# A change to a kernel

A Trainium2 kernel in Tile for eight cores. Each change is traced through the code before it is run; then its result is given, and at the end why.

## The inputs

From the reference program:

~~~python
kernel_name = 'mk_flamingo_gated_d1_seqx_r8_03339c'
~~~

The reference program's inputs, by name, type and shape, before any split over the cores:

~~~text
x: bfloat16 [4, 256, 128]
ctx_768: bfloat16 [4, 512, 96]
g_xattn: bfloat16 [1]
g_ffn: bfloat16 [1]
L0_xattn_Wq: bfloat16 [128, 128]
L0_xattn_bq: bfloat16 [128]
L0_xattn_Wk: bfloat16 [96, 128]
L0_xattn_bk: bfloat16 [128]
L0_xattn_Wv: bfloat16 [96, 128]
L0_xattn_bv: bfloat16 [128]
L0_ffn_norm1_w: bfloat16 [128]
L0_ffn_norm2_w: bfloat16 [128]
L0_ffn_wq: bfloat16 [128, 128]
L0_ffn_wk: bfloat16 [128, 128]
L0_ffn_wv: bfloat16 [128, 128]
L0_ffn_wo: bfloat16 [128, 128]
L0_ffn_router_w: bfloat16 [128, 8]
L0_ffn_sh_gate: bfloat16 [128, 256]
L0_ffn_sh_up: bfloat16 [128, 256]
L0_ffn_sh_down: bfloat16 [256, 128]
L0_ffn_e_gate: bfloat16 [8, 128, 256]
L0_ffn_e_up: bfloat16 [8, 128, 256]
L0_ffn_e_down: bfloat16 [8, 256, 128]
~~~

## The kernel

This version passes the check below.

~~~python
import concourse.bass as bass
from concourse import mybir
from concourse.masks import make_identity
BF = mybir.dt.bfloat16
F32 = mybir.dt.float32
ALU = mybir.AluOpType
ACTF = mybir.ActivationFunctionType
AX = mybir.AxisListType
LNEXP = "natural_log_exp_and_others"
SILU = "silu_and_others"
def input_shard_spec():
    pair = ("core_a", "core_b")
    return {"x": (pair, None, None), "ctx_768": (pair, None, None)}
def kernel(tc, ins, outs):
    nc = tc.nc
    out = outs[0]
    x, ctx = ins["x"], ins["ctx_768"]
    W = {k[3:]: v for k, v in ins.items() if k.startswith("L0_")}
    with tc.sbuf_pool(name="sb", bufs=1) as sb, tc.psum_pool(name="ps", bufs=8) as ps:
        def psum(shape, dt=F32):
            return ps.tile(shape, dt, name="pst", tag="ps")
        def T(shape, dt, name):
            return sb.tile(shape, dt, name=name)
        def load(name, shape, src, eng=nc.sync):
            t = T(shape, BF, name)
            eng.dma_start(out=t[:], in_=src)
            return t
        def col(name, w, eng=nc.sync):
            return load(name, [128, 1], w.rearrange("(p o) -> p o", o=1), eng)
        def row(w):
            return w.rearrange("(o p) -> o p", o=1)
        xs = load("xs", [128, 2, 128], x.rearrange("o (t p) d -> p (o t) d", p=128))
        cs = load("cs", [128, 4, 96], ctx.rearrange("o (t p) d -> p (o t) d", p=128), nc.scalar)
        Wk = load("Wk", [96, 128], W["xattn_Wk"][:, :], nc.scalar)
        Wq = load("Wq", [128, 128], W["xattn_Wq"][:, :])
        Wv = load("Wv", [96, 128], W["xattn_Wv"][:, :], nc.scalar)
        bq = col("bq", W["xattn_bq"])
        bk = col("bk", W["xattn_bk"])
        nc.scalar.preload_act_table_set(LNEXP)
        ident = T([128, 128], BF, "ident")
        make_identity(nc, ident[:])
        bv = load("bv", [1, 128], row(W["xattn_bv"]), nc.gpsimd)
        gx = load("gx", [128, 1], row(ins["g_xattn"]).to_broadcast([128, 1]), nc.gpsimd)
        gf = load("gf", [128, 1], row(ins["g_ffn"]).to_broadcast([128, 1]), nc.gpsimd)
        n1 = col("n1", W["ffn_norm1_w"], nc.gpsimd)
        n2 = col("n2", W["ffn_norm2_w"], nc.gpsimd)
        wq = load("wq", [128, 128], W["ffn_wq"][:, :])
        wk = load("wk", [128, 128], W["ffn_wk"][:, :])
        wv = load("wv", [128, 128], W["ffn_wv"][:, :])
        wo = load("wo", [128, 128], W["ffn_wo"][:, :])
        rw = load("rw", [128, 8], W["ffn_router_w"][:, :])
        shg = load("shg", [128, 256], W["ffn_sh_gate"][:, :])
        shu = load("shu", [128, 256], W["ffn_sh_up"][:, :])
        eg = load("eg", [128, 8, 256], W["ffn_e_gate"].rearrange("e p f -> p e f"))
        eu = load("eu", [128, 8, 256], W["ffn_e_up"].rearrange("e p f -> p e f"))
        shd = load("shd", [128, 2, 128], W["ffn_sh_down"].rearrange("(c p) d -> p c d", p=128))
        ed = load("ed", [128, 8, 2, 128], W["ffn_e_down"].rearrange("e (c p) d -> p e c d", p=128))
        ones = T([1, 128], BF, "ones")
        nc.vector.memset(ones[:], 1.0)
        vx = T([128, 4, 129], BF, "vx")
        nc.vector.memset(vx[:, :, 128:129], 1.0)
        vs = T([128, 2, 16, 9], BF, "vs")
        nc.vector.memset(vs[:, :, :, 8:9], 1.0)
        eps5 = T([128, 1], F32, "eps5")
        nc.vector.memset(eps5[:], 1e-5)
        eps11 = T([128, 1], F32, "eps11")
        nc.vector.memset(eps11[:], 1e-11)
        eps6 = T([128, 1], F32, "eps6")
        nc.vector.memset(eps6[:], 1e-6)
        wqm = T([128, 4, 136], BF, "wqm")
        nc.vector.memset(wqm[:], 0.0)
        half = nc.partition_id() % 2
        ctp = psum([96, 4, 128], BF)
        for c in range(4):
            nc.tensor.transpose(ctp[:, c, :], cs[:, c, :], ident[:])
        cT = T([96, 512], BF, "cT")
        nc.vector.tensor_copy(cT[:], ctp[:].rearrange("p c k -> p (c k)"))
        kp = psum([128, 512])
        nc.tensor.matmul(kp[:], Wk[:], cT[:], start=True, stop=True)
        kT = T([128, 512], BF, "kT")
        nc.scalar.activation(kT[:], kp[:], ACTF.Identity, bias=bk[:])
        last_exp = [None]
        def rstd(name, src, bias, n, scale=1.0):
            a = T([128, n], F32, name + "_l")
            nc.scalar.activation(a[:], src, ACTF.Ln, bias=bias[:], scale=scale)
            r = T([128, n], F32, name)
            last_exp[0] = nc.scalar.activation(r[:], a[:], ACTF.Exp, scale=-0.5)
            return r
        st = T([128, 2, 6], F32, "st")
        mv = T([128, 2, 2], F32, "mv")
        for t in range(2):
            nc.vector.bn_stats(st[:, t, :], xs[:, t, :])
        for t in range(2):
            nc.vector.bn_aggr(mv[:, t, :], st[:, t, :])
        r1 = rstd("r1", mv[:, :, 1], eps5, 2)
        xn = T([128, 2, 128], BF, "xn")
        xtp = psum([128, 2, 128], BF)
        for t in range(2):
            nc.vector.tensor_scalar(xn[:, t, :], xs[:, t, :], mv[:, t, 0:1], r1[:, t:t + 1], ALU.subtract, ALU.mult)
            nc.tensor.transpose(xtp[:, t, :], xn[:, t, :], ident[:])
        xnT = T([128, 256], BF, "xnT")
        nc.vector.tensor_copy(xnT[:], xtp[:].rearrange("p t k -> p (t k)"))
        qp = psum([128, 256])
        nc.tensor.matmul(qp[:], Wq[:], xnT[:], start=True, stop=True)
        qT = T([128, 256], BF, "qT")
        nc.vector.tensor_scalar(qT[:], qp[:], bq[:], 128.0 ** -0.5, ALU.add, ALU.mult)
        def tanh_col(name, g):
            a = T([128, 1], F32, name + "_e")
            nc.scalar.activation(a[:], g[:], ACTF.Exp, scale=2.0)
            b = T([128, 1], F32, name + "_p")
            nc.vector.tensor_scalar(b[:], a[:], 1.0, None, ALU.add)
            c = T([128, 1], F32, name + "_r")
            nc.vector.reciprocal(c[:], b[:])
            d = T([128, 1], F32, name)
            nc.vector.tensor_scalar(d[:], c[:], -2.0, 1.0, ALU.mult, ALU.add)
            return d
        tgx = tanh_col("tgx", gx)
        vp = psum([128, 4, 128])
        for c in range(4):
            nc.tensor.matmul(vp[:, c, :], cT[:, c * 128:(c + 1) * 128], Wv[:], start=True, stop=False)
            nc.tensor.matmul(vp[:, c, :], ones[:], bv[:], start=False, stop=True)
        nc.vector.tensor_scalar(vx[:, :, 0:128], vp[:], tgx[:], None, ALU.mult)
        PT = T([128, 4, 256], BF, "PT")
        for cc in range(2):
            s = psum([128, 2, 256])
            for c in range(2):
                nc.tensor.matmul(s[:, c, :], kT[:, (2 * cc + c) * 128:(2 * cc + c + 1) * 128], qT[:], start=True, stop=True)
            nc.scalar.activation(PT[:, 2 * cc:2 * cc + 2, :], s[:], ACTF.Exp)
        x2 = T([128, 2, 128], F32, "x2")
        os_ = [psum([128, 129]) for t in range(2)]
        for cc in range(2):
            for t in range(2):
                for c in (2 * cc, 2 * cc + 1):
                    nc.tensor.matmul(os_[t][:], PT[:, c, t * 128:(t + 1) * 128], vx[:, c, :], start=c == 0, stop=c == 3)
        st2 = T([128, 2, 6], F32, "st2")
        mv2 = T([128, 2, 2], F32, "mv2")
        for t in range(2):
            rs = T([128, 1], F32, f"rs{t}")
            nc.vector.reciprocal(rs[:], os_[t][:, 128:129])
            nc.vector.scalar_tensor_tensor(x2[:, t, :], os_[t][:, 0:128], rs[:], xs[:, t, :], ALU.mult, ALU.add)
        for t in range(2):
            nc.vector.bn_stats(st2[:, t, :], x2[:, t, :])
        for t in range(2):
            nc.vector.bn_aggr(mv2[:, t, :], st2[:, t, :])
        r23 = rstd("r23", mv2[:, :, 1], eps11, 2, scale=1.0 + 1e-6)
        h = T([128, 2, 128], BF, "h")
        hT = T([128, 256], BF, "hT")
        for t in range(2):
            nc.vector.tensor_scalar(h[:, t, :], x2[:, t, :], mv2[:, t, 0:1], r23[:, t:t + 1], ALU.subtract, ALU.mult)
            htp = psum([128, 128], BF)
            nc.tensor.transpose(htp[:], h[:, t, :], ident[:])
            if t == 0:
                nc.scalar.copy(hT[:, 0:128], htp[:])
            else:
                nc.vector.tensor_copy(hT[:, 128:256], htp[:])
        n1f = T([128, 1], F32, "n1f")
        nc.vector.tensor_copy(n1f[:], n1[:])
        n1q = T([128, 1], F32, "n1q")
        nc.vector.tensor_scalar(n1q[:], n1[:], 8.0 ** -0.5, None, ALU.mult)
        wqd = wqm[:].rearrange("p i r -> p (i r)")[:, 0:512].rearrange("p (i c) -> p i c", i=4)
        for i in range(4):
            nc.gpsimd.tensor_scalar(wqd[:, i, :].rearrange("p (j r) -> p j r", r=32)[:, :, 8 * i:8 * i + 8],
                                    wq[:].rearrange("p (j r) -> p j r", r=32)[:, :, 8 * i:8 * i + 8], n1q[:], None, ALU.mult)
        wks = T([128, 128], BF, "wks")
        nc.gpsimd.tensor_scalar(wks[:], wk[:], n1f[:], None, ALU.mult)
        wvs = T([128, 128], BF, "wvs")
        nc.gpsimd.tensor_scalar(wvs[:], wv[:], n1f[:], None, ALU.mult)
        kps = psum([128, 256])
        nc.tensor.matmul(kps[:], wks[:], hT[:], start=True, stop=True)
        qps = psum([128, 4, 128])
        for i in range(4):
            nc.tensor.matmul(qps[:, i, :], wqd[:, i, :], hT[:, bass.ds(half * 128, 128)], start=True, stop=True)
        vps = psum([128, 2, 128])
        for c in range(2):
            nc.tensor.matmul(vps[:, c, :], hT[:, c * 128:(c + 1) * 128], wvs[:], start=True, stop=True)
        kt = T([128, 256], BF, "kt")
        nc.scalar.copy(kt[:], kps[:])
        qt = T([128, 512], BF, "qt")
        nc.vector.tensor_copy(qt[:], qps[:].rearrange("p i q -> p (i q)"))
        nc.vector.tensor_copy(vs[:, :, :, 0:8], vps[:].rearrange("p c (h d) -> p c h d", d=8))
        pt = T([128, 4, 2, 4, 128], BF, "pt")
        for j in range(4):
            for c in range(2):
                s = psum([128, 512])
                nc.tensor.matmul(s[:], kt[32 * j:32 * j + 32, c * 128:(c + 1) * 128], qt[32 * j:32 * j + 32, :], start=True, stop=True)
                nc.scalar.activation(pt[:, j, c].rearrange("p i q -> p (i q)"), s[:], ACTF.Exp)
        cx = T([128, 16, 8], BF, "cx")
        cxT = [T([64, 128], BF, f"cxT{i}") for i in range(2)]
        wo2 = T([64, 128], BF, "wo2")
        nc.gpsimd.dma_start(out=wo2[:], in_=W["ffn_wo"][64:128, :])
        for hf in range(2):
            o = psum([128, 8, 9])
            for j in (2 * hf, 2 * hf + 1):
                for i in range(4):
                    for c in range(2):
                        hd = 4 * j + i
                        nc.tensor.matmul(o[:, hd - 8 * hf, :], pt[:, j, c, i, :], vs[:, c, hd, :], start=c == 0, stop=c == 1)
            rz = T([128, 8, 1], F32, f"rz{hf}")
            nc.vector.reciprocal(rz[:], o[:, :, 8:9])
            nc.vector.tensor_mul(cx[:, 8 * hf:8 * hf + 8, :], o[:, :, 0:8], rz[:].to_broadcast([128, 8, 8]))
            cxp = psum([64, 128], BF)
            nc.tensor.transpose(cxp[:], cx[:, 8 * hf:8 * hf + 8, :].rearrange("p h d -> p (h d)"), ident[:])
            nc.vector.tensor_copy(cxT[hf][:], cxp[:])
        wop = psum([128, 128])
        nc.tensor.matmul(wop[:], cxT[0][:], wo[0:64, :], start=True, stop=False)
        nc.tensor.matmul(wop[:], cxT[1][:], wo2[:], start=False, stop=True)
        tgf = tanh_col("tgf", gf)
        r2 = rstd("r2", mv2[:, :, 1], eps5, 2)
        x2o = T([128, 128], F32, "x2o")
        nc.gpsimd.tensor_copy(x2o[:], x2[:].rearrange("p t d -> p (t d)")[:, bass.ds(half * 128, 128)])
        mo = T([128, 2], F32, "mo")
        nc.gpsimd.tensor_copy(mo[:], mv2[:].rearrange("p t d -> p (t d)")[:, bass.ds(half * 2, 2)])
        ro = T([128, 1], F32, "ro")
        nc.gpsimd.tensor_copy(ro[:], r2[:, bass.ds(half, 1)])
        Xo = T([128, 128], F32, "Xo")
        nc.gpsimd.tensor_scalar(Xo[:], x2o[:], mo[:, 0:1], ro[:], ALU.subtract, ALU.mult)
        n2f = T([128, 1], F32, "n2f")
        nc.vector.tensor_copy(n2f[:], n2[:])
        X2 = T([128, 128], F32, "X2")
        nc.vector.tensor_add(X2[:], wop[:], Xo[:])
        sq = T([128, 128], F32, "sq")
        msq = T([128, 1], F32, "msq")
        nc.vector.scalar_tensor_tensor(sq[:], X2[:], 1.0, X2[:], ALU.mult, ALU.mult, accum_out=msq[:])
        r4 = rstd("r4", msq[:], eps6, 1, scale=1.0 / 128)
        with tc.issue_after(last_exp[0].ins):
            nc.scalar.preload_act_table_set(SILU)
        h2 = T([128, 128], BF, "h2")
        nc.vector.tensor_scalar(h2[:], X2[:], r4[:], None, ALU.mult)
        h2p = psum([128, 128], BF)
        nc.tensor.transpose(h2p[:], h2[:], ident[:])
        h2T = T([128, 128], BF, "h2T")
        nc.vector.tensor_scalar(h2T[:], h2p[:], n2f[:], None, ALU.mult)
        units = [(0,), (1, 2), (3, 4), (5, 6), (7, 8)]
        sgs, hds = {}, {}
        def wt(kind, e):
            if e == 0:
                return (shg[:], shu[:], shd[:])[kind]
            return (eg[:, e - 1, :], eu[:, e - 1, :], ed[:, e - 1])[kind]
        def gate_up(u):
            es = units[u]
            n = len(es)
            gp = psum([128, n, 2, 128])
            for k, e in enumerate(es):
                for c in range(2):
                    nc.tensor.matmul(gp[:, k, c, :], wt(0, e)[:, c * 128:(c + 1) * 128], h2T[:], start=True, stop=True)
            sg = T([128, n, 2, 128], BF, f"sg{u}")
            nc.scalar.activation(sg[:], gp[:], ACTF.Silu)
            up = psum([128, n, 2, 128])
            for k, e in enumerate(es):
                for c in range(2):
                    nc.tensor.matmul(up[:, k, c, :], wt(1, e)[:, c * 128:(c + 1) * 128], h2T[:], start=True, stop=True)
            hd = T([128, n, 2, 128], BF, f"hd{u}")
            nc.vector.tensor_mul(hd[:], up[:], sg[:])
            hds[u] = hd
        gate_up(0)
        lp = psum([128, 8])
        nc.tensor.matmul(lp[:], h2T[:], rw[:], start=True, stop=True)
        top = T([128, 8], F32, "top")
        nc.vector.max(top[:], lp[:])
        hm = T([128, 1], F32, "hm")
        nc.vector.tensor_scalar(hm[:], top[:, 0:1], -0.5, None, ALU.mult)
        th = T([128, 8], F32, "th")
        nc.scalar.activation(th[:], lp[:], ACTF.Tanh, bias=hm[:], scale=0.5)
        mk = T([128, 8], F32, "mk")
        nc.vector.tensor_scalar(mk[:], lp[:], top[:, 1:2], 0.5, ALU.is_ge, ALU.mult)
        gate_up(1)
        den = T([128, 8], F32, "den")
        nc.vector.tensor_scalar(den[:], th[:], -1.0, 1.0, ALU.mult, ALU.add)
        rden = T([128, 8], F32, "rden")
        nc.vector.reciprocal(rden[:], den[:])
        ex = T([128, 8], F32, "ex")
        Z = T([128, 1], F32, "Z")
        nc.vector.scalar_tensor_tensor(ex[:], th[:], 1.0, rden[:], ALU.add, ALU.mult, accum_out=Z[:])
        rZ = T([128, 1], F32, "rZ")
        nc.vector.reciprocal(rZ[:], Z[:])
        pm = T([128, 8], F32, "pm")
        hs = T([128, 1], F32, "hs")
        nc.vector.scalar_tensor_tensor(pm[:], ex[:], 1.0, mk[:], ALU.mult, ALU.mult, accum_out=hs[:])
        nb = T([128, 1], F32, "nb")
        nc.vector.tensor_scalar(nb[:], hs[:], rZ[:], -1.0, ALU.mult, ALU.mult)
        tw = T([128, 8], F32, "tw")
        nc.scalar.activation(tw[:], ex[:], ACTF.Tanh, bias=nb[:], scale=rZ[:])
        comb = T([128, 8], F32, "comb")
        nc.vector.scalar_tensor_tensor(comb[:], tw[:], 1.0, mk[:], ALU.add, ALU.mult)
        acc0 = T([128, 128], F32, "acc0")
        nc.vector.scalar_tensor_tensor(acc0[:], X2[:], tgf[:], x2o[:], ALU.mult, ALU.add)
        fin = psum([128, 128])
        for c in range(2):
            nc.tensor.matmul(fin[:], hds[0][:, 0, c, :], shd[:, c, :], start=c == 0, stop=False)
        for u in range(1, 5):
            if u < 4:
                gate_up(u + 1)
            es = units[u]
            yp = psum([128, 2, 128])
            for k, e in enumerate(es):
                for c in range(2):
                    nc.tensor.matmul(yp[:, k, :], hds[u][:, k, c, :], wt(2, e)[:, c, :], start=c == 0, stop=c == 1)
            if u < 4:
                ty = T([128, 2, 128], BF, f"ty{u}")
                for k, e in enumerate(es):
                    nc.scalar.activation(ty[:, k, :], yp[:, k, :], ACTF.Copy, scale=comb[:, e - 1:e])
                for k, e in enumerate(es):
                    nc.tensor.matmul(fin[:], ident[:], ty[:, k, :], start=False, stop=(u == 3 and k == 1))
            else:
                y7 = T([128, 128], F32, "y7")
                nc.vector.scalar_tensor_tensor(y7[:], yp[:, 0, :], comb[:, 6:7], y6[:], ALU.mult, ALU.add)
                y8 = T([128, 128], F32, "y8")
                nc.vector.scalar_tensor_tensor(y8[:], yp[:, 1, :], comb[:, 7:8], y7[:], ALU.mult, ALU.add)
            if u == 3:
                y6 = T([128, 128], F32, "y6")
                nc.vector.tensor_copy(y6[:], fin[:])
        res = T([128, 128], BF, "res")
        nc.vector.scalar_tensor_tensor(res[:], y8[:], tgf[:], acc0[:], ALU.mult, ALU.add)
        every = T([128, 8, 128], BF, "every")
        with tc.collective(replica_groups=[list(range(8))], shared_outs=[every[:]], sems=1) as cc:
            (recv,) = cc.sems
            cc.remote_dma_broadcast_einops(every[:], res[:], remote_sem=recv, repeat="R p f -> S p R f")
            cc.wait_inc(recv, 16, acquire=[every[:]])
        nc.sync.dma_start(out=out.rearrange("b (t p) d -> p (b t) d", p=128), in_=every[:])
~~~

## The check

Each version is built for the chip and then run in the instruction-level simulator with its race detector on. The run must end, and the outputs must be finite and agree with the reference within bounds. A version can fail by a data race, a semaphore race, a deadlock, NaN or inf, wrong values, a read of memory that it has not written, or a refusal by the build. The simulator fills memory that was never written with NaN and refuses most reads of bytes that still belong to an earlier tile. Tile gives a tile its slot at its first write; tiles of one tag take their slots in the order in which the code first writes them, while other ready work may be reordered; a deadlock over slots is found when the kernel is built.

## Change 1, to the kernel above

~~~diff
--- before.py
+++ after.py
@@ -8,6 +8,8 @@
 AX = mybir.AxisListType
 LNEXP = "natural_log_exp_and_others"
 SILU = "silu_and_others"
+Z_LO, Z_HI = 1e-24, 1e30
+NEED = 18 * 1024
 def input_shard_spec():
     pair = ("core_a", "core_b")
     return {"x": (pair, None, None), "ctx_768": (pair, None, None)}
@@ -120,39 +122,6 @@
             nc.tensor.matmul(vp[:, c, :], cT[:, c * 128:(c + 1) * 128], Wv[:], start=True, stop=False)
             nc.tensor.matmul(vp[:, c, :], ones[:], bv[:], start=False, stop=True)
         nc.vector.tensor_scalar(vx[:, :, 0:128], vp[:], tgx[:], None, ALU.mult)
-        PT = T([128, 4, 256], BF, "PT")
-        for cc in range(2):
-            s = psum([128, 2, 256])
-            for c in range(2):
-                nc.tensor.matmul(s[:, c, :], kT[:, (2 * cc + c) * 128:(2 * cc + c + 1) * 128], qT[:], start=True, stop=True)
-            nc.scalar.activation(PT[:, 2 * cc:2 * cc + 2, :], s[:], ACTF.Exp)
-        x2 = T([128, 2, 128], F32, "x2")
-        os_ = [psum([128, 129]) for t in range(2)]
-        for cc in range(2):
-            for t in range(2):
-                for c in (2 * cc, 2 * cc + 1):
-                    nc.tensor.matmul(os_[t][:], PT[:, c, t * 128:(t + 1) * 128], vx[:, c, :], start=c == 0, stop=c == 3)
-        st2 = T([128, 2, 6], F32, "st2")
-        mv2 = T([128, 2, 2], F32, "mv2")
-        for t in range(2):
-            rs = T([128, 1], F32, f"rs{t}")
-            nc.vector.reciprocal(rs[:], os_[t][:, 128:129])
-            nc.vector.scalar_tensor_tensor(x2[:, t, :], os_[t][:, 0:128], rs[:], xs[:, t, :], ALU.mult, ALU.add)
-        for t in range(2):
-            nc.vector.bn_stats(st2[:, t, :], x2[:, t, :])
-        for t in range(2):
-            nc.vector.bn_aggr(mv2[:, t, :], st2[:, t, :])
-        r23 = rstd("r23", mv2[:, :, 1], eps11, 2, scale=1.0 + 1e-6)
-        h = T([128, 2, 128], BF, "h")
-        hT = T([128, 256], BF, "hT")
-        for t in range(2):
-            nc.vector.tensor_scalar(h[:, t, :], x2[:, t, :], mv2[:, t, 0:1], r23[:, t:t + 1], ALU.subtract, ALU.mult)
-            htp = psum([128, 128], BF)
-            nc.tensor.transpose(htp[:], h[:, t, :], ident[:])
-            if t == 0:
-                nc.scalar.copy(hT[:, 0:128], htp[:])
-            else:
-                nc.vector.tensor_copy(hT[:, 128:256], htp[:])
         n1f = T([128, 1], F32, "n1f")
         nc.vector.tensor_copy(n1f[:], n1[:])
         n1q = T([128, 1], F32, "n1q")
@@ -165,155 +134,243 @@
         nc.gpsimd.tensor_scalar(wks[:], wk[:], n1f[:], None, ALU.mult)
         wvs = T([128, 128], BF, "wvs")
         nc.gpsimd.tensor_scalar(wvs[:], wv[:], n1f[:], None, ALU.mult)
-        kps = psum([128, 256])
-        nc.tensor.matmul(kps[:], wks[:], hT[:], start=True, stop=True)
-        qps = psum([128, 4, 128])
-        for i in range(4):
-            nc.tensor.matmul(qps[:, i, :], wqd[:, i, :], hT[:, bass.ds(half * 128, 128)], start=True, stop=True)
-        vps = psum([128, 2, 128])
-        for c in range(2):
-            nc.tensor.matmul(vps[:, c, :], hT[:, c * 128:(c + 1) * 128], wvs[:], start=True, stop=True)
-        kt = T([128, 256], BF, "kt")
-        nc.scalar.copy(kt[:], kps[:])
-        qt = T([128, 512], BF, "qt")
-        nc.vector.tensor_copy(qt[:], qps[:].rearrange("p i q -> p (i q)"))
-        nc.vector.tensor_copy(vs[:, :, :, 0:8], vps[:].rearrange("p c (h d) -> p c h d", d=8))
-        pt = T([128, 4, 2, 4, 128], BF, "pt")
-        for j in range(4):
-            for c in range(2):
-                s = psum([128, 512])
-                nc.tensor.matmul(s[:], kt[32 * j:32 * j + 32, c * 128:(c + 1) * 128], qt[32 * j:32 * j + 32, :], start=True, stop=True)
-                nc.scalar.activation(pt[:, j, c].rearrange("p i q -> p (i q)"), s[:], ACTF.Exp)
-        cx = T([128, 16, 8], BF, "cx")
-        cxT = [T([64, 128], BF, f"cxT{i}") for i in range(2)]
-        wo2 = T([64, 128], BF, "wo2")
-        nc.gpsimd.dma_start(out=wo2[:], in_=W["ffn_wo"][64:128, :])
-        for hf in range(2):
-            o = psum([128, 8, 9])
-            for j in (2 * hf, 2 * hf + 1):
-                for i in range(4):
-                    for c in range(2):
-                        hd = 4 * j + i
-                        nc.tensor.matmul(o[:, hd - 8 * hf, :], pt[:, j, c, i, :], vs[:, c, hd, :], start=c == 0, stop=c == 1)
-            rz = T([128, 8, 1], F32, f"rz{hf}")
-            nc.vector.reciprocal(rz[:], o[:, :, 8:9])
-            nc.vector.tensor_mul(cx[:, 8 * hf:8 * hf + 8, :], o[:, :, 0:8], rz[:].to_broadcast([128, 8, 8]))
-            cxp = psum([64, 128], BF)
-            nc.tensor.transpose(cxp[:], cx[:, 8 * hf:8 * hf + 8, :].rearrange("p h d -> p (h d)"), ident[:])
-            nc.vector.tensor_copy(cxT[hf][:], cxp[:])
-        wop = psum([128, 128])
-        nc.tensor.matmul(wop[:], cxT[0][:], wo[0:64, :], start=True, stop=False)
-        nc.tensor.matmul(wop[:], cxT[1][:], wo2[:], start=False, stop=True)
+        wo2 = load("wo2", [64, 128], W["ffn_wo"][64:128, :], nc.gpsimd)
         tgf = tanh_col("tgf", gf)
-        r2 = rstd("r2", mv2[:, :, 1], eps5, 2)
-        x2o = T([128, 128], F32, "x2o")
-        nc.gpsimd.tensor_copy(x2o[:], x2[:].rearrange("p t d -> p (t d)")[:, bass.ds(half * 128, 128)])
-        mo = T([128, 2], F32, "mo")
-        nc.gpsimd.tensor_copy(mo[:], mv2[:].rearrange("p t d -> p (t d)")[:, bass.ds(half * 2, 2)])
-        ro = T([128, 1], F32, "ro")
-        nc.gpsimd.tensor_copy(ro[:], r2[:, bass.ds(half, 1)])
-        Xo = T([128, 128], F32, "Xo")
-        nc.gpsimd.tensor_scalar(Xo[:], x2o[:], mo[:, 0:1], ro[:], ALU.subtract, ALU.mult)
         n2f = T([128, 1], F32, "n2f")
         nc.vector.tensor_copy(n2f[:], n2[:])
-        X2 = T([128, 128], F32, "X2")
-        nc.vector.tensor_add(X2[:], wop[:], Xo[:])
-        sq = T([128, 128], F32, "sq")
-        msq = T([128, 1], F32, "msq")
-        nc.vector.scalar_tensor_tensor(sq[:], X2[:], 1.0, X2[:], ALU.mult, ALU.mult, accum_out=msq[:])
-        r4 = rstd("r4", msq[:], eps6, 1, scale=1.0 / 128)
-        with tc.issue_after(last_exp[0].ins):
-            nc.scalar.preload_act_table_set(SILU)
-        h2 = T([128, 128], BF, "h2")
-        nc.vector.tensor_scalar(h2[:], X2[:], r4[:], None, ALU.mult)
-        h2p = psum([128, 128], BF)
-        nc.tensor.transpose(h2p[:], h2[:], ident[:])
-        h2T = T([128, 128], BF, "h2T")
-        nc.vector.tensor_scalar(h2T[:], h2p[:], n2f[:], None, ALU.mult)
-        units = [(0,), (1, 2), (3, 4), (5, 6), (7, 8)]
-        sgs, hds = {}, {}
         def wt(kind, e):
             if e == 0:
                 return (shg[:], shu[:], shd[:])[kind]
             return (eg[:, e - 1, :], eu[:, e - 1, :], ed[:, e - 1])[kind]
-        def gate_up(u):
-            es = units[u]
-            n = len(es)
-            gp = psum([128, n, 2, 128])
-            for k, e in enumerate(es):
-                for c in range(2):
-                    nc.tensor.matmul(gp[:, k, c, :], wt(0, e)[:, c * 128:(c + 1) * 128], h2T[:], start=True, stop=True)
-            sg = T([128, n, 2, 128], BF, f"sg{u}")
-            nc.scalar.activation(sg[:], gp[:], ACTF.Silu)
-            up = psum([128, n, 2, 128])
-            for k, e in enumerate(es):
-                for c in range(2):
-                    nc.tensor.matmul(up[:, k, c, :], wt(1, e)[:, c * 128:(c + 1) * 128], h2T[:], start=True, stop=True)
-            hd = T([128, n, 2, 128], BF, f"hd{u}")
-            nc.vector.tensor_mul(hd[:], up[:], sg[:])
-            hds[u] = hd
-        gate_up(0)
-        lp = psum([128, 8])
-        nc.tensor.matmul(lp[:], h2T[:], rw[:], start=True, stop=True)
-        top = T([128, 8], F32, "top")
-        nc.vector.max(top[:], lp[:])
-        hm = T([128, 1], F32, "hm")
-        nc.vector.tensor_scalar(hm[:], top[:, 0:1], -0.5, None, ALU.mult)
-        th = T([128, 8], F32, "th")
-        nc.scalar.activation(th[:], lp[:], ACTF.Tanh, bias=hm[:], scale=0.5)
-        mk = T([128, 8], F32, "mk")
-        nc.vector.tensor_scalar(mk[:], lp[:], top[:, 1:2], 0.5, ALU.is_ge, ALU.mult)
-        gate_up(1)
-        den = T([128, 8], F32, "den")
-        nc.vector.tensor_scalar(den[:], th[:], -1.0, 1.0, ALU.mult, ALU.add)
-        rden = T([128, 8], F32, "rden")
-        nc.vector.reciprocal(rden[:], den[:])
-        ex = T([128, 8], F32, "ex")
-        Z = T([128, 1], F32, "Z")
-        nc.vector.scalar_tensor_tensor(ex[:], th[:], 1.0, rden[:], ALU.add, ALU.mult, accum_out=Z[:])
-        rZ = T([128, 1], F32, "rZ")
-        nc.vector.reciprocal(rZ[:], Z[:])
-        pm = T([128, 8], F32, "pm")
-        hs = T([128, 1], F32, "hs")
-        nc.vector.scalar_tensor_tensor(pm[:], ex[:], 1.0, mk[:], ALU.mult, ALU.mult, accum_out=hs[:])
-        nb = T([128, 1], F32, "nb")
-        nc.vector.tensor_scalar(nb[:], hs[:], rZ[:], -1.0, ALU.mult, ALU.mult)
-        tw = T([128, 8], F32, "tw")
-        nc.scalar.activation(tw[:], ex[:], ACTF.Tanh, bias=nb[:], scale=rZ[:])
-        comb = T([128, 8], F32, "comb")
-        nc.vector.scalar_tensor_tensor(comb[:], tw[:], 1.0, mk[:], ALU.add, ALU.mult)
-        acc0 = T([128, 128], F32, "acc0")
-        nc.vector.scalar_tensor_tensor(acc0[:], X2[:], tgf[:], x2o[:], ALU.mult, ALU.add)
-        fin = psum([128, 128])
-        for c in range(2):
-            nc.tensor.matmul(fin[:], hds[0][:, 0, c, :], shd[:, c, :], start=c == 0, stop=False)
-        for u in range(1, 5):
-            if u < 4:
-                gate_up(u + 1)
-            es = units[u]
-            yp = psum([128, 2, 128])
-            for k, e in enumerate(es):
-                for c in range(2):
-                    nc.tensor.matmul(yp[:, k, :], hds[u][:, k, c, :], wt(2, e)[:, c, :], start=c == 0, stop=c == 1)
-            if u < 4:
-                ty = T([128, 2, 128], BF, f"ty{u}")
+        def rest(guard):
+            pre = "g_" if guard else ""
+            def T(shape, dt, name):
+                return sb.tile(shape, dt, name=pre + name)
+            PT = T([128, 4, 256], BF, "PT")
+            if guard:
+                for t in range(2):
+                    s = psum([128, 512])
+                    nc.tensor.matmul(s[:], qT[:, t * 128:(t + 1) * 128], kT[:], start=True, stop=True)
+                    nm = T([128, 1], F32, f"nm{t}")
+                    nc.vector.tensor_reduce(nm[:], s[:], AX.X, ALU.max, negate=True)
+                    P = T([128, 512], BF, f"P{t}")
+                    nc.scalar.activation(P[:], s[:], ACTF.Exp, bias=nm[:])
+                    ptp = psum([128, 4, 128], BF)
+                    for c in range(4):
+                        nc.tensor.transpose(ptp[:, c, :], P[:, c * 128:(c + 1) * 128], ident[:])
+                    nc.vector.tensor_copy(PT[:, :, t * 128:(t + 1) * 128], ptp[:])
+            else:
+                for cc in range(2):
+                    s = psum([128, 2, 256])
+                    for c in range(2):
+                        nc.tensor.matmul(s[:, c, :], kT[:, (2 * cc + c) * 128:(2 * cc + c + 1) * 128], qT[:], start=True, stop=True)
+                    nc.scalar.activation(PT[:, 2 * cc:2 * cc + 2, :], s[:], ACTF.Exp)
+            x2 = T([128, 2, 128], F32, "x2")
+            zs = T([128, 18], F32, "zs")
+            os_ = [psum([128, 129]) for t in range(2)]
+            for cc in range(2):
+                for t in range(2):
+                    for c in (2 * cc, 2 * cc + 1):
+                        nc.tensor.matmul(os_[t][:], PT[:, c, t * 128:(t + 1) * 128], vx[:, c, :], start=c == 0, stop=c == 3)
+            st2 = T([128, 2, 6], F32, "st2")
+            mv2 = T([128, 2, 2], F32, "mv2")
+            for t in range(2):
+                rs = T([128, 1], F32, f"rs{t}")
+                nc.vector.reciprocal(rs[:], os_[t][:, 128:129])
+                nc.vector.scalar_tensor_tensor(x2[:, t, :], os_[t][:, 0:128], rs[:], xs[:, t, :], ALU.mult, ALU.add)
+            for t in range(2):
+                nc.vector.bn_stats(st2[:, t, :], x2[:, t, :])
+            for t in range(2):
+                nc.vector.bn_aggr(mv2[:, t, :], st2[:, t, :])
+            r23 = rstd(pre + "r23", mv2[:, :, 1], eps11, 2, scale=1.0 + 1e-6)
+            h = T([128, 2, 128], BF, "h")
+            hT = T([128, 256], BF, "hT")
+            for t in range(2):
+                nc.vector.tensor_scalar(h[:, t, :], x2[:, t, :], mv2[:, t, 0:1], r23[:, t:t + 1], ALU.subtract, ALU.mult)
+                htp = psum([128, 128], BF)
+                nc.tensor.transpose(htp[:], h[:, t, :], ident[:])
+                if t == 0:
+                    nc.scalar.copy(hT[:, 0:128], htp[:])
+                else:
+                    nc.vector.tensor_copy(hT[:, 128:256], htp[:])
+            if not guard:
+                for t in range(2):
+                    nc.vector.tensor_copy(zs[:, t:t + 1], os_[t][:, 128:129])
+            kps = psum([128, 256])
+            nc.tensor.matmul(kps[:], wks[:], hT[:], start=True, stop=True)
+            qps = psum([128, 4, 128])
+            for i in range(4):
+                nc.tensor.matmul(qps[:, i, :], wqd[:, i, :], hT[:, bass.ds(half * 128, 128)], start=True, stop=True)
+            vps = psum([128, 2, 128])
+            for c in range(2):
+                nc.tensor.matmul(vps[:, c, :], hT[:, c * 128:(c + 1) * 128], wvs[:], start=True, stop=True)
+            kt = T([128, 256], BF, "kt")
+            nc.scalar.copy(kt[:], kps[:])
+            qt = T([128, 512], BF, "qt")
+            nc.vector.tensor_copy(qt[:], qps[:].rearrange("p i q -> p (i q)"))
+            nc.vector.tensor_copy(vs[:, :, :, 0:8], vps[:].rearrange("p c (h d) -> p c h d", d=8))
+            r2 = rstd(pre + "r2", mv2[:, :, 1], eps5, 2)
+            x2o = T([128, 128], F32, "x2o")
+            nc.gpsimd.tensor_copy(x2o[:], x2[:].rearrange("p t d -> p (t d)")[:, bass.ds(half * 128, 128)])
+            mo = T([128, 2], F32, "mo")
+            nc.gpsimd.tensor_copy(mo[:], mv2[:].rearrange("p t d -> p (t d)")[:, bass.ds(half * 2, 2)])
+            ro = T([128, 1], F32, "ro")
+            nc.gpsimd.tensor_copy(ro[:], r2[:, bass.ds(half, 1)])
+            Xo = T([128, 128], F32, "Xo")
+            nc.gpsimd.tensor_scalar(Xo[:], x2o[:], mo[:, 0:1], ro[:], ALU.subtract, ALU.mult)
+            pt = T([128, 4, 2, 4, 128], BF, "pt")
+            if guard:
+                for j in range(4):
+                    for i in range(4):
+                        s = psum([128, 256])
+                        nc.tensor.matmul(s[:], qt[32 * j:32 * j + 32, i * 128:(i + 1) * 128], kt[32 * j:32 * j + 32, :], start=True, stop=True)
+                        nm = sb.tile([128, 1], F32, name="g_nmh", bufs=2)
+                        nc.vector.tensor_reduce(nm[:], s[:], AX.X, ALU.max, negate=True)
+                        P = sb.tile([128, 256], BF, name="g_Ph", bufs=2)
+                        nc.scalar.activation(P[:], s[:], ACTF.Exp, bias=nm[:])
+                        ptp = psum([128, 2, 128], BF)
+                        for c in range(2):
+                            nc.tensor.transpose(ptp[:, c, :], P[:, c * 128:(c + 1) * 128], ident[:])
+                        nc.vector.tensor_copy(pt[:, j, :, i, :], ptp[:])
+            else:
+                for j in range(4):
+                    for c in range(2):
+                        s = psum([128, 512])
+                        nc.tensor.matmul(s[:], kt[32 * j:32 * j + 32, c * 128:(c + 1) * 128], qt[32 * j:32 * j + 32, :], start=True, stop=True)
+                        nc.scalar.activation(pt[:, j, c].rearrange("p i q -> p (i q)"), s[:], ACTF.Exp)
+            cx = T([128, 16, 8], BF, "cx")
+            cxT = [T([64, 128], BF, f"cxT{i}") for i in range(2)]
+            for hf in range(2):
+                o = psum([128, 8, 9])
+                for j in (2 * hf, 2 * hf + 1):
+                    for i in range(4):
+                        for c in range(2):
+                            hd = 4 * j + i
+                            nc.tensor.matmul(o[:, hd - 8 * hf, :], pt[:, j, c, i, :], vs[:, c, hd, :], start=c == 0, stop=c == 1)
+                rz = T([128, 8, 1], F32, f"rz{hf}")
+                nc.vector.reciprocal(rz[:], o[:, :, 8:9])
+                nc.vector.tensor_mul(cx[:, 8 * hf:8 * hf + 8, :], o[:, :, 0:8], rz[:].to_broadcast([128, 8, 8]))
+                cxp = psum([64, 128], BF)
+                nc.tensor.transpose(cxp[:], cx[:, 8 * hf:8 * hf + 8, :].rearrange("p h d -> p (h d)"), ident[:])
+                nc.vector.tensor_copy(cxT[hf][:], cxp[:])
+                if not guard:
+                    nc.vector.tensor_copy(zs[:, 2 + 8 * hf:10 + 8 * hf], o[:, :, 8])
+            wop = psum([128, 128])
+            nc.tensor.matmul(wop[:], cxT[0][:], wo[0:64, :], start=True, stop=False)
+            nc.tensor.matmul(wop[:], cxT[1][:], wo2[:], start=False, stop=True)
+            X2 = T([128, 128], F32, "X2")
+            nc.vector.tensor_add(X2[:], wop[:], Xo[:])
+            sq = T([128, 128], F32, "sq")
+            msq = T([128, 1], F32, "msq")
+            nc.vector.scalar_tensor_tensor(sq[:], X2[:], 1.0, X2[:], ALU.mult, ALU.mult, accum_out=msq[:])
+            r4 = rstd(pre + "r4", msq[:], eps6, 1, scale=1.0 / 128)
+            with tc.issue_after(last_exp[0].ins):
+                nc.scalar.preload_act_table_set(SILU)
+            h2 = T([128, 128], BF, "h2")
+            nc.vector.tensor_scalar(h2[:], X2[:], r4[:], None, ALU.mult)
+            h2p = psum([128, 128], BF)
+            nc.tensor.transpose(h2p[:], h2[:], ident[:])
+            h2T = T([128, 128], BF, "h2T")
+            nc.vector.tensor_scalar(h2T[:], h2p[:], n2f[:], None, ALU.mult)
+            units = [(0,), (1, 2), (3, 4), (5, 6), (7, 8)]
+            hds = {}
+            def gate_up(u):
+                es = units[u]
+                n = len(es)
+                gp = psum([128, n, 2, 128])
                 for k, e in enumerate(es):
-                    nc.scalar.activation(ty[:, k, :], yp[:, k, :], ACTF.Copy, scale=comb[:, e - 1:e])
+                    for c in range(2):
+                        nc.tensor.matmul(gp[:, k, c, :], wt(0, e)[:, c * 128:(c + 1) * 128], h2T[:], start=True, stop=True)
+                sg = T([128, n, 2, 128], BF, f"sg{u}")
+                nc.scalar.activation(sg[:], gp[:], ACTF.Silu)
+                up = psum([128, n, 2, 128])
                 for k, e in enumerate(es):
-                    nc.tensor.matmul(fin[:], ident[:], ty[:, k, :], start=False, stop=(u == 3 and k == 1))
-            else:
-                y7 = T([128, 128], F32, "y7")
-                nc.vector.scalar_tensor_tensor(y7[:], yp[:, 0, :], comb[:, 6:7], y6[:], ALU.mult, ALU.add)
-                y8 = T([128, 128], F32, "y8")
-                nc.vector.scalar_tensor_tensor(y8[:], yp[:, 1, :], comb[:, 7:8], y7[:], ALU.mult, ALU.add)
-            if u == 3:
-                y6 = T([128, 128], F32, "y6")
-                nc.vector.tensor_copy(y6[:], fin[:])
-        res = T([128, 128], BF, "res")
-        nc.vector.scalar_tensor_tensor(res[:], y8[:], tgf[:], acc0[:], ALU.mult, ALU.add)
-        every = T([128, 8, 128], BF, "every")
-        with tc.collective(replica_groups=[list(range(8))], shared_outs=[every[:]], sems=1) as cc:
-            (recv,) = cc.sems
-            cc.remote_dma_broadcast_einops(every[:], res[:], remote_sem=recv, repeat="R p f -> S p R f")
-            cc.wait_inc(recv, 16, acquire=[every[:]])
-        nc.sync.dma_start(out=out.rearrange("b (t p) d -> p (b t) d", p=128), in_=every[:])
+                    for c in range(2):
+                        nc.tensor.matmul(up[:, k, c, :], wt(1, e)[:, c * 128:(c + 1) * 128], h2T[:], start=True, stop=True)
+                hd = T([128, n, 2, 128], BF, f"hd{u}")
+                nc.vector.tensor_mul(hd[:], up[:], sg[:])
+                hds[u] = hd
+            gate_up(0)
+            lp = psum([128, 8])
+            nc.tensor.matmul(lp[:], h2T[:], rw[:], start=True, stop=True)
+            top = T([128, 8], F32, "top")
+            nc.vector.max(top[:], lp[:])
+            hm = T([128, 1], F32, "hm")
+            nc.vector.tensor_scalar(hm[:], top[:, 0:1], -0.5, None, ALU.mult)
+            th = T([128, 8], F32, "th")
+            nc.scalar.activation(th[:], lp[:], ACTF.Tanh, bias=hm[:], scale=0.5)
+            mk = T([128, 8], F32, "mk")
+            nc.vector.tensor_scalar(mk[:], lp[:], top[:, 1:2], 0.5, ALU.is_ge, ALU.mult)
+            gate_up(1)
+            den = T([128, 8], F32, "den")
+            nc.vector.tensor_scalar(den[:], th[:], -1.0, 1.0, ALU.mult, ALU.add)
+            rden = T([128, 8], F32, "rden")
+            nc.vector.reciprocal(rden[:], den[:])
+            ex = T([128, 8], F32, "ex")
+            Z = T([128, 1], F32, "Z")
+            nc.vector.scalar_tensor_tensor(ex[:], th[:], 1.0, rden[:], ALU.add, ALU.mult, accum_out=Z[:])
+            rZ = T([128, 1], F32, "rZ")
+            nc.vector.reciprocal(rZ[:], Z[:])
+            pm = T([128, 8], F32, "pm")
+            hs = T([128, 1], F32, "hs")
+            nc.vector.scalar_tensor_tensor(pm[:], ex[:], 1.0, mk[:], ALU.mult, ALU.mult, accum_out=hs[:])
+            nb = T([128, 1], F32, "nb")
+            nc.vector.tensor_scalar(nb[:], hs[:], rZ[:], -1.0, ALU.mult, ALU.mult)
+            tw = T([128, 8], F32, "tw")
+            nc.scalar.activation(tw[:], ex[:], ACTF.Tanh, bias=nb[:], scale=rZ[:])
+            comb = T([128, 8], F32, "comb")
+            nc.vector.scalar_tensor_tensor(comb[:], tw[:], 1.0, mk[:], ALU.add, ALU.mult)
+            acc0 = T([128, 128], F32, "acc0")
+            nc.vector.scalar_tensor_tensor(acc0[:], X2[:], tgf[:], x2o[:], ALU.mult, ALU.add)
+            fin = psum([128, 128])
+            for c in range(2):
+                nc.tensor.matmul(fin[:], hds[0][:, 0, c, :], shd[:, c, :], start=c == 0, stop=False)
+            for u in range(1, 5):
+                if u < 4:
+                    gate_up(u + 1)
+                es = units[u]
+                yp = psum([128, 2, 128])
+                for k, e in enumerate(es):
+                    for c in range(2):
+                        nc.tensor.matmul(yp[:, k, :], hds[u][:, k, c, :], wt(2, e)[:, c, :], start=c == 0, stop=c == 1)
+                if u < 4:
+                    ty = T([128, 2, 128], BF, f"ty{u}")
+                    for k, e in enumerate(es):
+                        nc.scalar.activation(ty[:, k, :], yp[:, k, :], ACTF.Copy, scale=comb[:, e - 1:e])
+                    for k, e in enumerate(es):
+                        nc.tensor.matmul(fin[:], ident[:], ty[:, k, :], start=False, stop=(u == 3 and k == 1))
+                else:
+                    y7 = T([128, 128], F32, "y7")
+                    nc.vector.scalar_tensor_tensor(y7[:], yp[:, 0, :], comb[:, 6:7], y6[:], ALU.mult, ALU.add)
+                    y8 = T([128, 128], F32, "y8")
+                    nc.vector.scalar_tensor_tensor(y8[:], yp[:, 1, :], comb[:, 7:8], y7[:], ALU.mult, ALU.add)
+                if u == 3:
+                    y6 = T([128, 128], F32, "y6")
+                    nc.vector.tensor_copy(y6[:], fin[:])
+            res = T([128, 130], BF, "res")
+            nc.vector.memset(res[:, 128:130], 0.0)
+            nc.vector.scalar_tensor_tensor(res[:, 0:128], y8[:], tgf[:], acc0[:], ALU.mult, ALU.add)
+            if not guard:
+                zl = T([128, 18], F32, "zl")
+                nc.vector.tensor_scalar(zl[:], zs[:], Z_HI, None, ALU.is_le)
+                zo = T([128, 18], F32, "zo")
+                zc = T([128, 1], F32, "zc")
+                nc.vector.scalar_tensor_tensor(zo[:], zs[:], Z_LO, zl[:], ALU.is_ge, ALU.mult, accum_out=zc[:])
+                nc.vector.tensor_copy(res[:, 128:129], zc[:])
+            every = T([128, 8, 130], BF, "every")
+            with tc.collective(replica_groups=[list(range(8))], shared_outs=[every[:]], sems=1) as cc:
+                (recv,) = cc.sems
+                cc.remote_dma_broadcast_einops(every[:], res[:], remote_sem=recv, repeat="R p f -> S p R f")
+                cc.wait_inc(recv, 16, acquire=[every[:]])
+            nc.sync.dma_start(out=out.rearrange("b (t p) d -> p (b t) d", p=128), in_=every[:, :, 0:128])
+            return every
+        every = rest(False)
+        cnt = psum([1, 8])
+        onec = T([128, 1], BF, "onec")
+        nc.gpsimd.memset(onec[:], 1.0)
+        nc.tensor.matmul(cnt[:], onec[:], every[:, :, 128], start=True, stop=True)
+        cti = T([1, 1], mybir.dt.int32, "cti")
+        nc.vector.tensor_reduce(cti[:], cnt[:], AX.X, ALU.add)
+        total = nc.values_load(cti[0:1, 0:1], min_val=0, max_val=18 * 1024)
+        with tc.If(total < NEED):
+            rest(True)
~~~

### Trace

1. The hunks in order.
 - Hunk 1 adds `Z_LO, Z_HI` and `NEED = 18 * 1024`.
 - Hunk 2 takes cross-attention out of the straight-line body. The n1f/n1q/wqd/wks/wvs preparation now comes before it.
 - Hunk 3 loads `wo2` through `load`, and moves `tgf` and `n2f` earlier. It wraps the rest in `rest(guard)`, whose local `T` prefixes names with `g_`.
 - Within `rest`, the guard branch subtracts row maxima and transposes P. The fast branch adds `zs`, `zl`, `zo` and `zc`. `res` grows to [128,130] and `every` to [128,8,130].
 - After `rest(False)` come `cnt` (PSUM tag "ps"), `onec`, `cti`, `values_load`, and `tc.If(total < NEED)` around `rest(True)`.

2. Names. Does any inner tile share a slot with an outer one? The inner `T` returns `sb.tile(shape, dt, name=pre + name)`; the fast pass uses the old names once, the guard pass uses `g_...`. `rstd` closes over the outer `T`, but it receives `pre + "r23"`, `pre + "r2"` and `pre + "r4"`, so `g_r23_l` differs from `r23_l`. `gate_up` lies inside `rest` and takes the prefixed `T`. `load` and `tanh_col` use the outer `T` and are called outside `rest`. No tag with one buffer receives two live tiles.

3. Who writes the moved operands? `wo2 = load("wo2", [64, 128], ...)` writes all 64 rows by DMA before the matmul `cxT[1][:], wo2[:]`. Both operands start at partition 0. `tgf` reads `gf`, which was loaded earlier. `wqd` reads `wq`, `n1q` and the zeroed `wqm`. All precede their readers in the code, so Tile draws each edge.

4. `zs` coverage. For t=0,1, `zs[:, t:t + 1]` writes columns 0 and 1. For hf=0, `2 + 8 * hf:10 + 8 * hf` is 2:10, and for hf=1 it is 10:18. All 18 columns are written before `zl` reads `zs[:]`. The source `o[:, :, 8]` is [128,8], matching the destination. Each copy has a single PSUM input and is on VectorE, which is legal. In the guard pass `g_zs` is created and neither written nor read, so it takes no slot.

5. PSUM slots. The os tiles now live until the `zs` copies, which come after both hT copies. First writes run s, s, os0, os1, htp, htp, kps, qps, vps. At vps the previous eight are s, s, os0, os1, htp0, htp1, kps, qps. vps needs one to be free. The s tiles are released once the Exps into PT finish, and those wait on nothing later. Could the os release wait on a tile behind it? `nc.vector.tensor_copy(zs[:, t:t + 1], os_[t][:, 128:129])` needs only os, and the preceding vector copies need htp1, which already has a slot. No cycle forms. In the head loop o stays live until its `zs` copy. In the code that copy follows the cxT copy, which needs cxp. With o, cxp and the old s tiles draining, eight slots suffice; the next o comes behind them.

6. The expert loop at u=1: fin is held, gate_up(2) takes gp and up, then yp. At u=3 the y6 copy releases fin, and u=4 needs only yp. At most a handful are live. `cnt` comes next, after every fast tile has had its readers, so it gets a slot. In the guard pass each t uses s and ptp, and each head also uses s and ptp; s is released by its reduction and its Exp, ptp by its copy.

7. The count. `zl` is 1 where zs <= 1e30. `zo` is (zs >= 1e-24) * zl, summed into `zc` by the same accum_out form from which Z takes a sum with op1 mult. A good row gives 18, exact in bf16. `res[:, 128:130]` is memset first, then column 128 is copied, a WAW that Tile orders; columns 0:128 come from the final combine. So all 130 columns are written before the broadcast.

8. `cnt`: stationary `onec` [128,1], moving `every[:, :, 128]` [128,8] with step 130, output [1,8] in one bank with start=True. Each entry is 128*18 = 2304; eight give 18432 = 18*1024 = NEED, exact in fp32. `total < NEED` is then false, and `max_val=18 * 1024` admits 18432. An off-by-one here would send every run through the guard; equality keeps it out. Each `every` holds the same eight blocks on all cores, so no core takes the branch alone and waits for peers.

9. `cti` is int32 [1,1] in SBUF, written by a VectorE reduction of fp32 PSUM. The dtype is four bytes and the value is below 2^24, so conversion is exact. Would a builder check on accumulation refuse an integer output of an add? The printed lines do not show such a check; the Trainium skill notes that VectorE computes in fp32 and that integers are exact only below 2^24, which covers the value. A residual risk stays here.

10. The guard's shapes, since they are built even if skipped. `qT[:, t * 128:...]` [128,128] against kT [128,512] gives s [128,512], one bank. P transposes go into ptp [128,4,128] BF, 1 KiB, and the copy to `PT[:, :, t * 128:(t + 1) * 128]` is [128,4,128]. Heads: lhsT [32,128] and rhs [32,256] both start at partition 32*j, last at 96; the output is [128,256]. The destination `pt[:, j, :, i, :]` is [128,2,128]. `negate=True` gives the Exp a bias of -max in fp32 [128,1]. All fit the readers of PT and pt.

11. Activation tables: the guard's Exp follows SILU being active. The Trainium skill's ScalarE page says a missing function gives garbage with no fault, yet the back end places a load before each activation that needs one. The branch is not entered with these sums anyway: the check's inputs gave finite results in the unshifted version, and an exp sum outside 1e-24 to 1e30 would need scores near 69 in size.

12. The collective inside the If. `g_every` and its semaphore are separate from the first exchange. Is `out` written twice without order? Both are DMAs from tiles within Tile's dependency tracking, the second inside a discrete If block. When the branch is skipped, neither its sends nor its waits run on any core, by step 8. Whether the builder accepts a collective inside an If is not shown.

13. Space: the largest growth is a second pt (8 KiB), five sg/hd pairs of at most 1 KiB a tile, PT, P and `g_every`; the weights eg, eu and ed are 4 KiB each. The total stays far below 208 KiB.

14. Weighing: no ordering, shape or value fault is found. The riskiest new access is the count read `every[:, :, 128]` feeding the branch, closed by `cc.wait_inc(recv, 16, acquire=[every[:]])` and the exact 18432. The remaining doubt is a builder refusal of the int32 reduction or the conditional collective. The forecast is a pass.

Verdict before the run: it passes the check (chance of passing: 69 in 100).

### Result

The version was refused by the build.

~~~text
ValueError: Not accumulating in float32! This might be a precision bug. Fix or silence `with nc.allow_low_precision(reason=...):`
~~~

## Trying a fix

Steps 9 and 14 named this doubt: the message "Not accumulating in float32!" fits `nc.vector.tensor_reduce(cti[:], cnt[:], AX.X, ALU.add)`, whose int32 `cti` receives the sum. The repair sums in float32 and converts afterwards. The `accum_out` tiles are F32, and the guard's reductions are maxima into F32.

~~~diff
--- before.py
+++ after.py
@@ -371,5 +371,7 @@
         nc.tensor.matmul(cnt[:], onec[:], every[:, :, 128], start=True, stop=True)
         cti = T([1, 1], mybir.dt.int32, "cti")
-        nc.vector.tensor_reduce(cti[:], cnt[:], AX.X, ALU.add)
+        ctf = T([1, 1], F32, "ctf")
+        nc.vector.tensor_reduce(ctf[:], cnt[:], AX.X, ALU.add)
+        nc.vector.tensor_copy(cti[:], ctf[:])
         total = nc.values_load(cti[0:1, 0:1], min_val=0, max_val=18 * 1024)
         with tc.If(total < NEED):
~~~

The add now ends in the F32 tile `ctf`, and the copy only converts 18432, an exact integer below 2^24, so `total < NEED` stays false. The new tile takes four bytes of data per partition, and Tile orders the copy behind the reduction. The refusal may have hidden a later one: the register load, the collective inside the If, or the unwritten `g_zs`. None of the printed lines shows such a fault, so a pass is likelier than not. Chance of passing: 69 in 100.

The patched version passed the check.

The run confirms that the version builds and passes with the sum in `ctf`; it was not run on a chip. The patch cures the fault for the check: the add itself ends in float32, and a copy converts it. It gives up nothing of the change and adds one small tile and a copy. The result does not show whether `rest(True)` was entered, so the values of the guard pass are not proven.

## Why change 1 failed

A `tensor_reduce` with `ALU.add` must have a float32 output unless it stands under `nc.allow_low_precision(reason=...)`. The rule comes from the message and goes by dtype, not by value: 18432 lies below 2^24, and is refused all the same. Before the change the kernel had no `tensor_reduce` at all, and each sum taken through `accum_out=` went into an F32 tile.

On a chip. The build refuses this version, so no program exists and nothing reaches a chip.

The trace in hindsight. Step 9 states no false fact, but it weighed the deciding doubt too lightly. It stopped at exactly the right line and asked "Would a builder check on accumulation refuse an integer output of an add?", then answered that "The printed lines do not show such a check". But the operands were printed: int32 output, `ALU.add`, no permitting block. The step tested whether the value survives conversion, which is not what the check asks. Step 14 then kept the refusal as a remaining doubt and ranked a pass above it.

Step 11 gives one figure for both bounds: ln(1e30) is about 69, but ln(1e-24) is about -55, so a sum over 512 keys leaves the range at the low end once its largest score is somewhere between about -55 and -62. Finite results in the unshifted version do not by themselves place the sums inside the range either. This has no part in the refusal.

Step 13 never formed its total. Its conclusion agrees with the patched version, which builds with the same tiles plus one. The doubt in step 12 about whether the builder accepts a collective inside `tc.If` falls away too, as the patched version keeps it and passes.

To carry over. When a change adds a `tensor_reduce` with `ALU.add`, read the dtype of its output tile: anything but float32 outside an `allow_low_precision` block is refused by the build, however exact the values are.
